# A change to a kernel

A Trainium2 kernel in raw Bass. Each change is traced through the code before it is run; then its result is given, and at the end why.

## The kernel

This version passes the check below. Parts that the changes do not touch are left out, as marked.

~~~python
from contextlib import ExitStack
import concourse.bass as bass
from concourse import mybir
F32 = mybir.dt.float32
F32R = mybir.dt.float32r
BF16 = mybir.dt.bfloat16
ALU = mybir.AluOpType
ACT = mybir.ActivationFunctionType
AX = mybir.AxisListType
P = 128
BATCH, SEQ, D = 4, 256, 256
T = BATCH * SEQ
KD = D // P
W = 512
NCH = KD * T // W
LAYERS = 4
# ... lines 17 to 23 left out
BLOCK, SUPER = 64, 32
FF0 = 704
ROWS12 = 2 * FF0 // P
NB = FF0 * D // BLOCK
NSB = NB // SUPER
COLS12 = ROWS12 * D
COLS3 = KD * FF0
F0_TILES = [(f * P, min(P, FF0 - f * P)) for f in range((FF0 + P - 1) // P)]
class Kit:
    def __init__(self, nc):
        self.nc, self.numbers = nc, []
    def numbered(self, name):
        self.numbers.append(self.nc.alloc_semaphore(name=name))
# ... lines 37 to 39 left out
def halves(ap):
    return ap.rearrange("p h t -> p (h t)")
def make_kept(nc, k, sb):
    k.X = sb("X", [P, KD, T], F32)
    k.XC = sb("XC", [P, KD, T], F32)
    k.ONES = sb("ONES", [P, P], F32)
    k.IDB = sb("IDB", [P, P], BF16)
# ... lines 47 to 139 stand in the diff
        if s.res is not None:
            act.wait_ge(s.res, n + 1)
        if n >= 2:
            act.wait_ge(s.xc, n - 1)
        act.activation(s.SG[:, n % 2], chunk(k.X[:], j), ACT.Sigmoid).then_inc(s.sig, 1)
# ... lines 145 to 151 left out
def cond_vector(v, k, s, par, acc=None, XH=None, XL=None):
# ... lines 153 to 171 left out
class Cond:
    def __init__(self, name, sb, sem, residual):
        self.SG = sb(f"SG_{name}", [P, 2, W], F32)
        self.res = sem(f"res_{name}") if residual else None
        self.sig = sem(f"sig_{name}")
        self.xc = sem(f"xc_{name}")
        self.xh = sem(f"xh_{name}")
        self.xl = sem(f"xl_{name}")
def layer0(nc, k, io):
    b12, b3 = COLS12 // BLOCK, COLS3 // BLOCK
    NPAIR = 2 * len(F0_TILES)
    NSTEP = len(NF4_FROM)
    RING = 3
    nb12, nb3 = -(-COLS12 // W), -(-COLS3 // W)
    with ExitStack() as ctx:
        def sb(name, shape, dt):
            return ctx.enter_context(nc.sbuf_tensor(name, shape, dt))
        def sem(name):
            return k.numbered(name)
        banks = k.banks
        half_banks = [b[:].bitcast(BF16) for b in banks]
# ... lines 193 to 198 stand in the diff
        tf = sb("tf", [P, BATCH], F32)
        dfac = sb("dfac", [P, BATCH], F32)
        ew = sb("ew", [P, LAYERS * KD], F32)
        base = sb("base", [P, LAYERS * KD], F32)
        WQ = sb("WQ", [P, COLS12 + COLS3], BF16)
# ... lines 204 to 212 left out
        q_d = sb("q_d", [NSB, 3, SUPER], BF16)
        q_sum = sb("q_sum", [NSB, 3], F32)
        q_mean = sb("q_mean", [P, 3], BF16)
        q_amax = sb("q_amax", [NSB, 3], F32)
        q_ra = sb("q_ra", [NSB, 3], F32)
# ... lines 218 to 238 stand in the diff
            return t.rearrange("p (b e) -> p b e", e=n)
        def spread(t, n):
            return t.rearrange("p (b o) -> p b o", o=1).to_broadcast([P, t.shape[1], n])
        block = ctx.enter_context(nc.Block())
        @block.sync
# ... lines 244 to 250 stand in the diff
                         blocks(bm[:, 0:b12], D // BLOCK)).then_inc(s_out, 16)
            sp.dma_start(scal_d[2 * NB:3 * NB].rearrange("(t p b) -> p t b", p=P, b=FF0 // BLOCK),
                         blocks(bm[:, b12:], FF0 // BLOCK)).then_inc(s_out, 16)
            sp.wait_ge(s_out, 32)
            sp.dma_start(q_s[:], scal_d.rearrange("(w p b) -> p w b", w=3, b=SUPER)).then_inc(s_in, 16)
            sp.wait_ge(qs, 12)
            sp.dma_start(deq_d.rearrange("(w p b) -> p w b", w=3, b=SUPER), q_d[:]).then_inc(d_out, 16)
# ... lines 258 to 260 left out
            sp.dma_start(blocks(dq[:, b12:], FF0 // BLOCK),
                         deq_d[2 * NB:3 * NB].rearrange("(t p b) -> p t b", p=P, b=FF0 // BLOCK)).then_inc(d_in, 16)
        @block.gpsimd
        def _(pool):
            pool.memset(k.IDB[:], 0.0).then_inc(zeroed, 1)
            pool.memset(k.IDF[:], 0.0).then_inc(zeroed, 1)
            pool.wait_ge(zeroed, 2)
            for m in (k.IDB, k.IDF):
# ... lines 269 to 284 stand in the diff
                          io["cond"].to_broadcast([P, BATCH * 64])).then_inc(ld_c, 16)
            act.dma_start(WU[:], io["wu"]).then_inc(ld_c, 16)
            act.wait_ge(factors, 1)
            act.activation(tf[:], tsum[:], ACT.Sigmoid).then_inc(small, 1)
            act.wait_ge(ld_c, 32)
            act.activation(ew[:].rearrange("p (l h) -> p l h", h=KD), WU[:, :, 0, :], ACT.Exp).then_inc(k.expo, 1)
            act.wait_ge(k.expo, 1)
# ... lines 292 to 297 stand in the diff
            for n, (b, at, cnt, h, t) in enumerate([(2, 0, 8, 0, 0), (3, 0, 3, 0, 8), (3, 3, 5, 1, 0), (4, 0, 6, 1, 5)]):
                act.wait_ge(turned, b - 1)
                act.activation(WT12[:, h, t * P:(t + cnt) * P], half_banks[b][:, at * P:(at + cnt) * P],
                               ACT.Copy).then_inc(wt, 1)
            act.wait_ge(turned, 4)
            act.activation(WT3[:, 0:4, :].rearrange("p f d -> p (f d)"), half_banks[5][:, 0:4 * D], ACT.Copy).then_inc(wt, 1)
# ... lines 304 to 309 stand in the diff
                act.wait_ge(hmul, q + 1)
                if q >= 4:
                    act.wait_ge(down0, q - 3)
                act.activation(HH[0:size, q % 4], H[0:size, q % 2], ACT.Copy).then_inc(hhi, 1)
            for q in range(NPAIR):
# ... lines 315 to 323 left out
        def _(v):
            v.wait_ge(ld_c, 32)
            v.tensor_reduce(tsum[:], COND[:], AX.X, ALU.add).then_inc(factors, 1)
            v.wait_ge(ld_w, 32)
            v.tensor_reduce(bm[:, 0:b12], blocks(W12, BLOCK), AX.X, ALU.max,
                            apply_absolute_value=True).then_inc(bmax, 1)
            v.tensor_reduce(bm[:, b12:], blocks(W3, BLOCK), AX.X, ALU.max,
                            apply_absolute_value=True).then_inc(bmax, 1)
            v.wait_ge(bmax, 2)
            v.reciprocal(rbm[:], bm[:]).then_inc(scaled, 1)
# ... lines 334 to 347 stand in the diff
            v.wait_ge(factors, 2)
# ... lines 349 to 359 stand in the diff
                    if n >= RING:
                        v.wait_ge(summed, n - RING + 1)
                    v.tensor_scalar(STEP[:, n % RING, 0:cols], SC[:, at:at + cols], NF4_FROM[i],
# ... lines 363 to 378 stand in the diff
            v.tensor_tensor(q_c[:], q_s[:], each(q_mean[0:NSB]), ALU.subtract).then_inc(qs, 1)
            v.wait_ge(qs, 3)
            v.tensor_reduce(q_amax[:], q_c[:], AX.X, ALU.max, apply_absolute_value=True).then_inc(qs, 1)
            v.wait_ge(qs, 4)
            v.reciprocal(q_ra[:], q_amax[:]).then_inc(qs, 1)
            v.wait_ge(qs, 5)
            v.tensor_scalar(q_f[:], q_ra[:], 128.0, None, ALU.mult).then_inc(qs, 1)
            v.wait_ge(qs, 6)
            v.reciprocal(q_rf[:], q_f[:]).then_inc(qs, 1)
            v.tensor_tensor(q_y[:], q_c[:], each(q_f[:]), ALU.mult).then_inc(qs, 1)
            v.wait_ge(qs, 8)
            v.tensor_scalar(q_r[:], q_y[:], ROUND, ROUND, ALU.add, ALU.subtract).then_inc(qs, 1)
            v.wait_ge(qs, 9)
            v.tensor_scalar(q_r[:], q_r[:], -128.0, 127.0, ALU.max, ALU.min).then_inc(qs, 1)
            v.wait_ge(qs, 10)
# ... lines 394 to 403 stand in the diff
            def dequant(at, cols, where):
                for i, c in enumerate(range(0, cols, W)):
                    w = min(W, cols - c)
                    v.scalar_tensor_tensor(blocks(WQ[:, at + c:at + c + w], BLOCK),
                                           blocks(where[i][:, 0:w], BLOCK), NF4_VALUES[0],
                                           spread(dq[:, (at + c) // BLOCK:(at + c + w) // BLOCK], BLOCK),
                                           ALU.add, ALU.mult).then_inc(quant, 1)
            v.wait_ge(summed, NSTEP)
# ... lines 412 to 428 stand in the diff
                if q >= 2:
                    v.wait_ge(hlo, q - 1)
                v.tensor_tensor(H[0:size, q % 2], S[0:size, q % 2], banks[2 * (q % 2) + 1][0:size],
# ... lines 432 to 444 stand in the diff
                    w = min(W, cols - c)
                    mm = pe.matmul(where[b][:, 0:w], k.IDB[:], STEP[:, n % RING, c:c + w],
                                   start=(i == 0), stop=(i == NSTEP - 1))
# ... lines 448 to 459 stand in the diff
                                  WQ[:, t * D + h * P:t * D + (h + 1) * P], k.IDB[:])
# ... lines 461 to 466 stand in the diff
                    mm = pe.transpose(half_banks[bank][0:size, (2 * at + h) * P:(2 * at + h + 1) * P],
                                      WQ[:, COLS12 + h * FF0 + f0:COLS12 + h * FF0 + f0 + size], k.IDB[:])
                if f in (3, len(F0_TILES) - 1):
# ... lines 470 to 483 left out
            def down(q):
# ... lines 485 to 488 left out
                for m in range(KD):
                    for part in (HH, HL):
                        mm = pe.matmul(acc[2 * m + n][:], WT3[0:size, f, m * P:(m + 1) * P], part[0:size, q % 4],
                                       start=(f == 0 and part is HH), stop=(f == len(F0_TILES) - 1 and part is HL))
                mm.then_inc(down0, 1)
            for q in range(NPAIR + 2):
                if q < NPAIR:
                    up(q)
# ... lines 497 to 511 stand in the diff
        self.NP = 2 * FT
        self.weights, self.routed_d = weights, routed_d
        self.X, self.XR = (XH, XL), XR or (XH, XL)
# ... lines 515 to 521 left out
        self.B = sb(f"B_{name}", [P, 2, W], F32)
        self.H = sb(f"H_{name}", [P, 2, W], F32)
        self.HH = sb(f"HH_{name}", [P, 4, W], F32R)
        self.HL = sb(f"HL_{name}", [P, 4, W], F32R)
# ... lines 526 to 539 left out
    def load_raw(self, sp, i, slot):
        if not isinstance(i, int) or i >= 2:
            sp.wait_ge(self.w_low, 3 * (i - 1))
        sp.dma_start(self.RAW[:, slot], self.weights[bass.ds(i, 1)].rearrange("e p c -> (e p) c")).then_inc(
            self.raw_in[slot], 16)
    def load_tw(self, sp, i, slot):
        if not isinstance(i, int) or i >= 2:
            sp.wait_ge(self.upped, self.NP * (i - 1))
        size = P // self.ROWS
        for a in range(self.ROWS):
            row = self.routed_d[bass.ds((i - 1) * self.ROWS + a, 1), :]
            sp.dma_start(self.TW[a * size:(a + 1) * size, slot], row.to_broadcast([size, T])).then_inc(
                self.tw_in[slot], 16)
# ... lines 553 to 562 stand in the diff
            act.wait_ge(self.down, self.NP * (i - 1))
        c = slice(part * self.GCOLS, (part + 1) * self.GCOLS)
        act.activation(self.WH[:, slot, c], self.RAW[:, slot, c], ACT.Copy).then_inc(self.w_high, 1)
# ... lines 566 to 570 left out
    def up_pair(self, pe, i, slot, p):
        q = self.NP * i + p
        f, n = p // 2, p % 2
        banks = self.k.banks
# ... lines 575 to 580 left out
        for o in range(2):
            passes = [(h, w, x) for h in range(KD) for w, x in
                      ((self.WH, high), (self.WH, low), (self.WL, high))]
            for s, (h, w, x) in enumerate(passes):
                at = o * self.GCOLS + (h * self.FT + f) * P
# ... lines 586 to 588 left out
    def down_pair(self, pe, i, u, slot, p, last=False):
# ... lines 590 to 596 left out
        for m in range(KD):
            passes = ((self.WH, self.HH), (self.WH, self.HL), (self.WL, self.HH))
            for s, (w, x) in enumerate(passes):
                at = 2 * self.GCOLS + (f * KD + m) * P
# ... lines 601 to 604 left out
    def tensor(self, pe, hook, ready=None):
        NP = self.NP
        def body(i, r, u):
            slot = 0 if u is None else (1 + u) % 2
            if ready is not None and u is not None:
                ready()
            for p in range(NP):
                self.up_pair(pe, i, slot, p)
                if u is None:
                    hook(p)
                if p >= LAG:
                    self.down_pair(pe, i, u, slot, p - LAG, last=(isinstance(i, int) and i == EXPERTS_RUN - 1))
                elif u is not None:
                    before = None if (isinstance(i, int) and i == 1) else 1 - u
                    self.down_pair(pe, i - 1, before, 1 - slot, NP - LAG + p)
# ... lines 620 to 622 left out
    def vector(self, v, gain=None, shared=None):
# ... lines 624 to 632 left out
        def body(i, r, u):
            slot = 0 if u is None else (1 + u) % 2
            if u is None:
                v.wait_ge(self.tw_one, 1)
            else:
                v.wait_ge(self.tw_in[slot], 16 * self.ROWS * (r + 1))
            for p in range(NP):
                q = NP * i + p
                n = p % 2
                tw = self.TW[:, slot, n * W:(n + 1) * W]
                v.wait_ge(self.gate_up, q + 1)
                free = not isinstance(i, int) or q >= 2
                if free:
                    v.wait_ge(self.hidden, q - 1)
                v.tensor_tensor(self.B[:, p % 2], self.k.banks[2 * (p % 2) + 1][:], tw, ALU.mult).then_inc(self.upped, 1)
                if p >= 1:
                    product(i, p - 1)
# ... lines 650 to 658 stand in the diff
        product(EXPERTS_RUN - 1, NP - 1)
    def scalar(self, act, shared=None):
# ... lines 661 to 667 left out
        def body(i, r, u):
            for p in range(NP):
                q = NP * i + p
                act.wait_ge(self.gate_up, q + 1)
                gate = self.k.banks[2 * (p % 2)][:]
                if not isinstance(i, int) or q >= 2:
                    act.wait_ge(self.hidden, q - 1)
                act.activation(self.S[:, p % 2], gate, ACT.Silu).then_inc(self.silu, 1)
                if p >= 1:
                    high(i, u, p - 1)
                elif u is not None:
                    high(i - 1, None if (isinstance(i, int) and i == 1) else 1 - u, NP - 1)
                if 1 <= p <= 3 and not (isinstance(i, int) and i == EXPERTS_RUN - 1):
                    slot = 1 if u is None else u
                    self.split_high(act, i + 1, 1 if u is None else r + 2, slot, p - 1)
                if p == NP - 1 and u is None and shared is not None:
                    shared()
        each_expert(act, body)
        high(EXPERTS_RUN - 1, 1, NP - 1)
    def gpsimd(self, pool, hook):
        NP = self.NP
        def low(i, u, p):
            q = NP * i + p
            pool.wait_ge(self.h_high, q + 1)
            r = self.ring(u, p)
            pool.tensor_tensor(self.HL[:, r], self.H[:, p % 2], self.HH[:, r].bitcast(F32),
                               ALU.subtract).then_inc(self.h_low, 1)
        def body(i, r, u):
            for p in range(NP):
                if p >= 1:
                    low(i, u, p - 1)
# ... lines 699 to 709 stand in the diff
def layer1(nc, k, io):
    NT = T // P
    with ExitStack() as ctx:
        def sb(name, shape, dt):
            return ctx.enter_context(nc.sbuf_tensor(name, shape, dt))
        def sem(name):
            return k.numbered(name)
        banks = k.banks
        XH = sb("XH1", [P, KD, T], F32R)
        XL = sb("XL1", [P, KD, T], F32R)
        RW = sb("RW1", [P, KD, E1], F32)
        PRIO = sb("PRIO1", [P, E1], F32)
        top = sb("top1", [P, NT], F32)
# ... lines 723 to 726 left out
        routed_d = nc.dram_tensor("routed1", (E1 + 1, T), F32).ap()
# ... lines 728 to 730 left out
        XSH = sb("XSH1", [P, KD, T], F32R)
        XSL = sb("XSL1", [P, KD, T], F32R)
        cond = Cond("l1", sb, sem, residual=True)
        ex = Experts(nc, k, "l1", sb, sem, 2, 1, io["l1_experts"], routed_d, XH, XL, (XSH, XSL))
        r_in, prio, logits, rt, sc, turned, rows, sent, s_in, xs, xsh, xsl = [
# ... lines 736 to 741 left out
        def _(sp):
# ... lines 743 to 748 left out
            sp.dma_start(SCORE[:], routed_d[E1:E1 + 1].to_broadcast([P, T])).then_inc(s_in, 16)
            ex.load_tw(sp, 1, 1)
            ex.load_rest(sp)
        @block.gpsimd
        def _(pool):
            for e in range(E1):
                pool.memset(PRIO[:, e:e + 1], float(E1 - e)).then_inc(prio, 1)
# ... lines 756 to 771 stand in the diff
            for part in range(3):
                ex.split_high(act, 0, 1, 0, part)
# ... lines 774 to 785 left out
        def _(v):
# ... lines 787 to 794 left out
            v.tensor_tensor(KEY[:], EQ[:], PRIO[:].rearrange("p (o e) -> p o e", o=1).to_broadcast([P, NT, E1]),
                            ALU.mult).then_inc(rt, 1)
            v.wait_ge(rt, 3)
# ... lines 798 to 805 stand in the diff
                    if n < NCH:
                        j = ORDER[n]
# ... lines 808 to 843 left out
        def sb(name, shape, dt):
            return ctx.enter_context(nc.sbuf_tensor(name, shape, dt))
        def sem(name):
            return k.numbered(name)
        banks = k.banks
# ... lines 849 to 1077 left out
HEADS, HD = 16, 128
GROUPS = HEADS // 2
GCOL = 512
EPS3 = 1e-6
class Norm:
    def __init__(self, name, sb, sem, XH, XL, HN, col):
        self.XH, self.XL, self.HN, self.col = XH, XL, HN, col
        self.SQ = sb(f"SQ_{name}", [P, KD, T], F32)
        self.ms = sb(f"ms_{name}", [P, T // P], F32)
        self.rt = sb(f"rt_{name}", [P, T // P], F32)
        self.rstd = sb(f"rstd_{name}", [P, T // P], F32)
        self.sq, self.sums, self.mean, self.root, self.rec, self.spread, self.xn, self.xh, self.xl = [
            sem(f"{n}_{name}") for n in "sq sums mean root rec spread xn xh xl".split()]
# ... lines 1091 to 1143 left out
    for step in PLAN:
# ... lines 1145 to 1162 left out
def layer3_attention(nc, k, io):
    scale = float(HD) ** -0.5
    with ExitStack() as ctx:
        def sb(name, shape, dt):
            return ctx.enter_context(nc.sbuf_tensor(name, shape, dt))
        def sem(name):
            return ctx.enter_context(nc.semaphore(name))
        banks = k.banks
        XH = sb("XH3", [P, KD, T], F32R)
        XL = sb("XL3", [P, KD, T], F32R)
        HN = sb("HN3", [P, KD, T], F32)
# ... lines 1174 to 1179 left out
        V = sb("V3", [P, T // P, 2 * HD], F32)
# ... lines 1181 to 1230 left out
        def _(pool):
# ... lines 1232 to 1236 left out
            def body(g, u, r):
                if not (isinstance(g, int) and g == GROUPS - 1):
                    split_low(pool, g + 1, 1 if u is None else u)
# ... lines 1240 to 1247 left out
        def _(act):
# ... lines 1249 to 1255 left out
            def body(g, u, r):
                for kind, n, at in steps_of(g):
# ... lines 1258 to 1262 left out
                    if kind == "S":
# ... lines 1264 to 1267 left out
                        for i, (a, b) in enumerate(((0, P), (P, 3 * P))):
                            act.activation(EX[:, s, a:b], banks[2 + s][:, a:b], ACT.Exp, bias=nm[:, s, i:i + 1],
                                           scale=scale, accum_out=rs[:, s, i:i + 1]).then_inc(expd, 1)
# ... lines 1271 to 1287 left out
        def _(v):
# ... lines 1289 to 1293 left out
            def body(g, u, r):
                for kind, n, to in steps_of(g):
                    s = n % 2
                    q = 8 * g + n
                    free = later(g) or n >= 2
# ... lines 1299 to 1317 left out
                    if kind == "A":
                        v.wait_ge(ah, q + 1)
                        at = (n // 4, slice((n % 4) * SEQ, (n % 4 + 1) * SEQ))
# ... lines 1321 to 1329 left out
        def _(pe):
            norm.tensor(pe, k)
            pe.wait_ge(mask, 2)
            def project(g, slot, n):
# ... lines 1334 to 1342 left out
                if 4 <= n < 8:
                    for t in (2 * (n - 4), 2 * (n - 4) + 1):
                        passes = [(h, x, w) for h in range(KD) for x, w in ((XH, WH), (XL, WH), (XH, WL))]
                        for i, (h, x, w) in enumerate(passes):
                            at = 2 * GCOL + h * 2 * HD
# ... lines 1348 to 1350 left out
                else:
# ... lines 1352 to 1354 left out
                    for i, (h, x, w) in enumerate(passes):
                        at = (c2 // 2) * GCOL + (h * 2 + head) * HD
# ... lines 1357 to 1359 left out
            def output(slot, n, heads):
                m, half = n // 2, n % 2
                for head in heads:
                    for i, (w, x) in enumerate(((WH, AH), (WH, AL), (WL, AH))):
                        at = 3 * GCOL + head * D + m * P
# ... lines 1365 to 1367 left out
            def body(g, u, r):
                slot = 0 if u is None else (1 + u) % 2
                last = isinstance(g, int) and g == GROUPS - 1
                for kind, n, to in steps_of(g):
                    s = n % 2
                    q = 8 * g + n
                    free = later(g) or n >= 2
                    if kind == "C":
                        project(to, slot if n >= 4 else 1 - slot, n)
                    if kind == "S":
# ... lines 1378 to 1381 left out
                        at = b * SEQ
# ... lines 1383 to 1420 left out
def layer3_experts(nc, k, io):
    NT = T // P
    with ExitStack() as ctx:
        def sb(name, shape, dt):
            return ctx.enter_context(nc.sbuf_tensor(name, shape, dt))
        def sem(name):
            return ctx.enter_context(nc.semaphore(name))
        banks = k.banks
        XH = sb("XH4", [P, KD, T], F32R)
        XL = sb("XL4", [P, KD, T], F32R)
        HN = sb("HN4", [P, KD, T], F32)
# ... lines 1432 to 1441 left out
        routed_d = nc.dram_tensor("routed4", (EXPERTS3, T), F32).ap()
        norm = Norm("l3b", sb, sem, XH, XL, HN, 1)
        ex = Experts(nc, k, "l4", sb, sem, 3, 2, io["l3_experts"], routed_d, XH, XL)
# ... lines 1445 to 1450 left out
        def _(sp):
# ... lines 1452 to 1458 left out
            ex.load_tw(sp, 1, 1)
            ex.load_rest(sp)
        @block.gpsimd
        def _(pool):
# ... lines 1463 to 1469 stand in the diff
            for part in range(3):
                ex.split_high(act, 0, 1, 0, part)
            norm.scalar(act, k)
# ... lines 1473 to 1531 left out
def store(nc, k, io):
    with ExitStack() as ctx:
        added = ctx.enter_context(nc.semaphore("added"))
        owned = ctx.enter_context(nc.semaphore("owned"))
        sent = ctx.enter_context(nc.semaphore("sent"))
# ... lines 1537 to 1553 left out
        k.banks = [kept.enter_context(nc.psum_tensor(f"bank{i}", [P, W], F32)) for i in range(8)]
# ... lines 1555 to 1564 left out
def kernel(**inputs):
# ... lines 1566 to 1617 left out
    io = {name: nc.dram_tensor(name, x.shape, mybir.dt.from_np(x.dtype), kind="ExternalInput").ap()
          for name, x in host.items()}
    io["out"] = nc.dram_tensor("out", (P, KD * T), F32, kind="ExternalOutput").ap()
# ... lines 1621 to 1624 left out
~~~

## The check

Each version is built for the chip and then run in the instruction-level simulator with its race detector on. The run must end, and the outputs must be finite and agree with the reference within bounds. A version can fail by a data race, a semaphore race, a deadlock, NaN or inf, wrong values, a read of memory that it has not written, or a refusal by the build. The simulator fills memory that was never written with NaN and refuses most reads of bytes that still belong to an earlier tile.

## Change 1, to the kernel above

~~~diff
--- before.py
+++ after.py
@@ -47,93 +47,102 @@
     k.IDF = sb("IDF", [P, P], F32)
 def make_gain(nc, k, sb, sem):
     k.V = sb("V", [P, KD, T], F32)
+    k.VG = k.V
     k.EK = sb("EK", [P, KD, T], F32)
+    k.EKV = sb("EKV", [P, KD, T], F32)
     k.EUK = {layer: sb(f"EUK{layer}", [P, KD, T], F32) for layer in (2, 3)}
     k.GAIN = sb("GAIN", [P, 2, KD, T], F32)
     k.DEC = sb("DEC", [P, LAYERS * KD * BATCH], F32)
-    k.GF = sb("GF", [P, LAYERS * KD * BATCH], F32)
-    k.DROW = sb("DROW", [P, W + 1], F32)
-    k.ONES255 = sb("ONES255", [P, SEQ], F32)
-    k.PRE = sb("PRE", [P, 2, 3, W], F32)
-    k.TOUCH = sb("TOUCH", [P, 1], F32)
-    k.EKW = sb("EKW", [P, W], F32)
-    k.NFW = sb("NFW", [P, W], F32)
-    k.NBW = sb("NBW", [P, W], F32)
-    k.DFW = sb("DFW", [P, W], F32)
-    k.DBW = sb("DBW", [P, W], F32)
+    k.GF = sb("GF", [P, BATCH], F32)
+    k.WV = sb("WV", [P, 2, W], F32)
+    k.NF, k.NB, k.DF, k.DB = [[sb(f"{n}0", [P, W], F32)] for n in ("NF", "NB", "DF", "DB")]
     k.expo = sem("expo")
-    k.g_pre = sem("g_pre")
+    k.g_vg = sem("g_vg")
+    k.g_ekv = sem("g_ekv")
+    k.g_w = sem("g_w")
     k.g_scan = sem("g_scan")
-    k.g_ek = sem("g_ek")
-    k.g_num = sem("g_num")
-    k.g_den = sem("g_den")
+    k.g_sum = sem("g_sum")
+    k.g_add = sem("g_add")
+    k.g_rec = sem("g_rec")
     k.g_done = sem("g_done")
 def chunk(t, j):
     return halves(t)[:, bass.ds(j * W, W)]
-def gain_pool_pre(pool, k, c, layer, j, slot, free=False):
-    if not free:
-        pool.wait_ge(k.g_done, 2 * (c - 1))
+SUMMED = NCH
+def gain_layer(c):
+    return c // NCH, c % NCH
+def gain_slot(c):
+    return c % 2 if c < SUMMED else 0
+def gain_pool(pool, k, c):
+    layer, j = gain_layer(c)
+    if c >= 2:
+        pool.wait_ge(k.g_done, c - 1)
     pool.wait_ge(k.expo, 4 + layer)
-    v, ek, euk = chunk(k.V[:], j), chunk(k.EK[:], j), chunk(k.EUK[layer][:], j)
-    pool.tensor_tensor(k.PRE[:, slot, 2, :], ek, v, ALU.mult).then_inc(k.g_pre, 1)
-    pool.tensor_tensor(k.PRE[:, slot, 0, :], euk, ek, ALU.subtract).then_inc(k.g_pre, 1)
-    pool.wait_ge(k.g_pre, 4 * c + 2)
-    pool.tensor_tensor(k.TOUCH[:], k.PRE[:, slot, 0, 0:1], k.PRE[:, slot, 0, 0:1], ALU.mult).then_inc(k.g_pre, 1)
-    pool.tensor_tensor(k.PRE[:, slot, 1, :], k.PRE[:, slot, 0, :], v, ALU.mult).then_inc(k.g_pre, 1)
-def gain_pool_num(pool, k, c, slot):
-    pool.wait_ge(k.g_scan, 2 * c + 2)
-    pool.tensor_tensor(k.NFW[:], k.NFW[:], k.NBW[:], ALU.add).then_inc(k.g_num, 1)
-    pool.wait_ge(k.g_num, 2 * c + 1)
-    pool.tensor_tensor(k.NFW[:], k.NFW[:], k.PRE[:, slot, 1, :], ALU.add).then_inc(k.g_num, 1)
+    pool.tensor_tensor(k.WV[:, c % 2], chunk(k.EUK[layer][:], j), chunk(k.VG[:], j), ALU.mult).then_inc(k.g_w, 1)
+def gain_tensor(pe, k, c, den, num):
+    layer, j = gain_layer(c)
+    slot = gain_slot(c)
+    if c >= 1:
+        pe.wait_ge(k.g_done, c)
+    pe.wait_ge(k.g_scan, 8 * c + 4)
+    pe.wait_ge(k.expo, 4 + layer)
+    pe.matmul(den[:], k.IDF[:], k.DF[slot][:], start=True, stop=False)
+    pe.matmul(den[:], k.IDF[:], k.DB[slot][:], start=False, stop=False)
+    pe.matmul(den[:], k.IDF[:], chunk(k.EUK[layer][:], j), start=False, stop=True).then_inc(k.g_sum, 1)
+    pe.wait_ge(k.g_scan, 8 * c + 8)
+    pe.wait_ge(k.g_w, c + 1)
+    pe.matmul(num[:], k.IDF[:], k.NF[slot][:], start=True, stop=False)
+    pe.matmul(num[:], k.IDF[:], k.NB[slot][:], start=False, stop=False)
+    pe.matmul(num[:], k.IDF[:], k.WV[:, c % 2], start=False, stop=True).then_inc(k.g_sum, 1)
 class GainVector:
-    def __init__(self, v, k, c, layer, par, j, slot, first=False, fixed=False):
-        self.v, self.k, self.c, self.par, self.j, self.slot, self.first, self.fixed = (
-            v, k, c, par, j, slot, first, fixed)
-        self.at = 2 * (layer * NCH + j)
-        self.ek = chunk(k.EK[:], j) if fixed else k.EKW[:]
-        self.fw, self.bw = k.DROW[:, 0:W], k.DROW[:, 1:W + 1][:, ::-1]
+    def __init__(self, v, k, c):
+        self.v, self.k, self.c, self.slot = v, k, c, gain_slot(c)
+        self.layer, self.j = gain_layer(c)
+        self.at = 2 * c
     def piece(self, n):
-        (self.numerator, self.denominator, self.first_reciprocal, self.quotient)[n]()
-    def whole(self):
-        for n in range(4):
-            self.piece(n)
-    def numerator(self):
+        (self.den_scans, self.num_scans, self.add, self.divide)[n]()
+    def both_ways(self, of, fw, bw):
+        v, k = self.v, self.k
+        for s in range(2):
+            at = self.j * W + s * SEQ
+            dec = k.DEC[:, self.at + s:self.at + s + 1]
+            v.tensor_tensor_scan(fw[:, s * SEQ:(s + 1) * SEQ], dec.to_broadcast([P, SEQ]),
+                                 halves(of[:])[:, at:at + SEQ], 0.0, ALU.mult, ALU.add).then_inc(k.g_scan, 1)
+            v.tensor_tensor_scan(bw[:, s * SEQ:(s + 1) * SEQ - 1][:, ::-1], halves(of[:])[:, at + 1:at + SEQ][:, ::-1],
+                                 dec.to_broadcast([P, SEQ - 1]), 0.0, ALU.add, ALU.mult).then_inc(k.g_scan, 1)
+    def den_scans(self):
         v, k, c = self.v, self.k, self.c
-        ekv = k.PRE[:, self.slot, 2, :]
-        if not self.first:
-            v.wait_ge(k.g_done, 2 * c)
-        if not self.fixed:
-            v.tensor_scalar(k.EKW[:], chunk(k.EK[:], self.j), 1.0, None, ALU.mult).then_inc(k.g_ek, 1)
-        for s in range(2):
-            v.tensor_scalar(k.DROW[:, s * SEQ + 1:(s + 1) * SEQ], k.ONES255[:, 0:SEQ - 1],
-                            k.DEC[:, bass.ds(self.at + s, 1)], None, ALU.mult).then_inc(k.g_ek, 1)
-        v.wait_ge(k.g_pre, 4 * c + 4)
-        v.wait_ge(k.g_ek, 2 * c + 2 if self.fixed else 3 * c + 3 - 2 * NCH)
-        v.tensor_tensor_scan(k.NFW[:], self.fw, ekv, 0.0, ALU.mult, ALU.add).then_inc(k.g_scan, 1)
-        v.tensor_tensor_scan(k.NBW[:, ::-1], self.bw, ekv[:, ::-1], 0.0, ALU.mult, ALU.add).then_inc(k.g_scan, 1)
-    def denominator(self):
-        v, k, c = self.v, self.k, self.c
-        v.tensor_tensor_scan(k.DFW[:], self.fw, self.ek, 0.0, ALU.mult, ALU.add).then_inc(k.g_den, 1)
-        v.tensor_tensor_scan(k.DBW[:, ::-1], self.bw, self.ek[:, ::-1], 0.0, ALU.mult, ALU.add).then_inc(k.g_den, 1)
-        v.wait_ge(k.g_den, 7 * c + 2)
-        v.tensor_tensor(k.DFW[:], k.DFW[:], k.DBW[:], ALU.add).then_inc(k.g_den, 1)
-    def first_reciprocal(self):
-        v, k, c = self.v, self.k, self.c
-        v.wait_ge(k.g_den, 7 * c + 3)
-        v.tensor_tensor(k.DFW[:], k.DFW[:], k.PRE[:, self.slot, 0, :], ALU.add).then_inc(k.g_den, 1)
-        v.wait_ge(k.g_den, 7 * c + 4)
-        v.tensor_scalar(k.DFW[:], k.DFW[:], 1e-8, None, ALU.max).then_inc(k.g_den, 1)
-        v.wait_ge(k.g_den, 7 * c + 5)
-        v.reciprocal(k.DFW[:, 0:SEQ], k.DFW[:, 0:SEQ]).then_inc(k.g_den, 1)
-    def quotient(self):
-        v, k, c = self.v, self.k, self.c
-        v.reciprocal(k.DFW[:, SEQ:W], k.DFW[:, SEQ:W]).then_inc(k.g_den, 1)
-        v.wait_ge(k.g_den, 7 * c + 7)
-        v.wait_ge(k.g_num, 2 * c + 2)
-        for s in range(2):
-            out = halves(k.GAIN[:, self.par])[:, bass.ds(self.j * W + s * SEQ, SEQ)]
-            v.scalar_tensor_tensor(out, k.NFW[:, s * SEQ:(s + 1) * SEQ], k.GF[:, bass.ds(self.at + s, 1)],
-                                   k.DFW[:, s * SEQ:(s + 1) * SEQ], ALU.mult, ALU.mult).then_inc(k.g_done, 1)
+        free = c - 1 if c < SUMMED else c
+        if free > 0:
+            v.wait_ge(k.g_done, free)
+        self.both_ways(k.EK, k.DF[self.slot], k.DB[self.slot])
+    def num_scans(self):
+        self.v.wait_ge(self.k.g_ekv, self.j + 1)
+        self.both_ways(self.k.EKV, self.k.NF[self.slot], self.k.NB[self.slot])
+    def add(self):
+        v, k, c, s = self.v, self.k, self.c, self.slot
+        n = 4 * (c - SUMMED)
+        v.wait_ge(k.g_scan, 8 * c + 8)
+        v.tensor_tensor(k.DF[s][:], k.DF[s][:], k.DB[s][:], ALU.add).then_inc(k.g_add, 1)
+        v.tensor_tensor(k.NF[s][:], k.NF[s][:], k.NB[s][:], ALU.add).then_inc(k.g_add, 1)
+        v.wait_ge(k.expo, 4 + self.layer)
+        v.wait_ge(k.g_add, n + 1)
+        v.tensor_tensor(k.DF[s][:], k.DF[s][:], chunk(k.EUK[self.layer][:], self.j), ALU.add).then_inc(k.g_add, 1)
+        v.wait_ge(k.g_w, c + 1)
+        v.wait_ge(k.g_add, n + 2)
+        v.tensor_tensor(k.NF[s][:], k.NF[s][:], k.WV[:, c % 2], ALU.add).then_inc(k.g_add, 1)
+    def divide(self, den=None, num=None):
+        v, k, c, s = self.v, self.k, self.c, self.slot
+        if den is None:
+            den, num = k.DF[s][:], k.NF[s][:]
+            v.wait_ge(k.g_add, 4 * (c - SUMMED) + 4)
+        else:
+            v.wait_ge(k.g_sum, 2 * c + 1)
+        v.reciprocal(k.DF[s][:], den).then_inc(k.g_rec, 1)
+        if c < SUMMED:
+            v.wait_ge(k.g_sum, 2 * c + 2)
+        v.wait_ge(k.g_rec, c + 1)
+        v.scalar_tensor_tensor(chunk(k.GAIN[:, self.layer % 2], self.j), k.DF[s][:], 1e8, num,
+                               ALU.min, ALU.mult).then_inc(k.g_done, 1)
 ORDER = [0, 2, 1, 3]
 def cond_scalar(act, k, s, XH=None):
     for n, j in enumerate(ORDER):
@@ -193,6 +202,8 @@
         acc = [banks[4 + j] for j in range(NCH)]
         for layer in (0, 1):
             k.EUK[layer] = sb(f"EUK{layer}", [P, KD, T], F32)
+        for name, pair in (("NF1", k.NF), ("NB1", k.NB), ("DF1", k.DF), ("DB1", k.DB)):
+            pair.append(sb(name, [P, W], F32))
         COND = sb("COND", [P, BATCH, 64], F32)
         WU = sb("WU", [P, LAYERS, 2, KD], F32)
         tsum = sb("tsum", [P, BATCH], F32)
@@ -218,21 +229,22 @@
         q_f = sb("q_f", [NSB, 3], BF16)
         q_rf = sb("q_rf", [NSB, 3], F32)
         SC = sb("SC", [P, COLS12 + COLS3], BF16)
-        STEP = sb("STEP", [P, RING, COLS12], BF16)
         WT12 = sb("WT12", [P, KD, ROWS12 * P + 64], F32R)
         WT3 = sb("WT3", [P, len(F0_TILES), D], F32R)
         XH = sb("XH0", [P, KD, T], F32R)
         XL = sb("XL0", [P, KD, T], F32R)
         S = sb("S0", [P, 2, W], F32)
         H = sb("H0", [P, 2, W], F32)
-        HH = sb("HH0", [P, 4, W], F32R)
-        HL = sb("HL0", [P, 4, W], F32R)
         scal_d = nc.dram_tensor("block_max", (3 * NB,), BF16).ap()
         deq_d = nc.dram_tensor("block_scale", (3 * NB,), BF16).ap()
         cond = Cond("l0", sb, sem, residual=False)
-        names = """ld_w ld_x ld_c zeroed consts bmax s_out s_in qs qmean d_out d_in scaled step summed quant
+        with nc.sbuf_tensor("STEP", [P, RING, COLS12], BF16) as STEP:
+            pass
+        HH = sb("HH0", [P, 4, W], F32R)
+        HL = sb("HL0", [P, 4, W], F32R)
+        names = """ld_w ld_v ld_x ld_c zeroed consts bmax s_out s_in qs qmean d_out d_in scaled step summed quant
             turned wt factors small capped gate_up silu0 hmul hhi hlo down0""".split()
-        (ld_w, ld_x, ld_c, zeroed, consts, bmax, s_out, s_in, qs, qmean, d_out, d_in, scaled, step, summed,
+        (ld_w, ld_v, ld_x, ld_c, zeroed, consts, bmax, s_out, s_in, qs, qmean, d_out, d_in, scaled, step, summed,
          quant, turned, wt, factors, small, capped, gate_up, silu0, hmul, hhi, hlo, down0) = [
             sem(n + "_0") for n in names]
         def blocks(t, n):
@@ -244,7 +256,7 @@
         def _(sp):
             sp.dma_start(W12, io["w12"].rearrange("p t d -> p (t d)")).then_inc(ld_w, 16)
             sp.dma_start(W3, io["w3"].rearrange("p t d -> p (t d)")).then_inc(ld_w, 16)
-            sp.dma_start(k.V[:], io["side"]).then_inc(ld_x, 16)
+            sp.dma_start(k.V[:], io["side"]).then_inc(ld_v, 16)
             sp.dma_start(k.X[:], io["x"]).then_inc(ld_x, 16)
             sp.wait_ge(bmax, 2)
             sp.dma_start(scal_d[0:2 * NB].rearrange("(t p b) -> p t b", p=P, b=D // BLOCK),
@@ -269,16 +281,16 @@
                 pool.affine_select(out=m[:], in_=m[:], compare_op=ALU.not_equal, fill=1.0, base=0,
                                    pattern=[[-1, P]], channel_multiplier=1).then_inc(consts, 1)
             pool.memset(k.ONES[:], 1.0).then_inc(consts, 1)
-            pool.memset(k.ONES255[:], 1.0).then_inc(consts, 1)
-            pool.memset(k.DROW[:], 0.0).then_inc(consts, 1)
+            for t in (*k.NB, *k.DB):
+                for s in range(2):
+                    pool.memset(t[:, (s + 1) * SEQ - 1:(s + 1) * SEQ], 0.0).then_inc(consts, 1)
             pool.memset(WT12[:, :, ROWS12 * P:].bitcast(F32), 0.0).then_inc(consts, 1)
-            pool.wait_ge(ld_x, 32)
-            gain_pool_pre(pool, k, 0, 0, 0, 0, free=True)
-            gain_pool_pre(pool, k, 1, 0, 1, 1, free=True)
+            pool.wait_ge(k.expo, 3)
+            pool.wait_ge(k.g_vg, BATCH)
+            for j in range(NCH):
+                pool.tensor_tensor(chunk(k.EKV[:], j), chunk(k.EK[:], j), chunk(k.VG[:], j), ALU.mult).then_inc(k.g_ekv, 1)
             for c in range(2 * NCH):
-                gain_pool_num(pool, k, c, c % 2)
-                if c + 2 < 2 * NCH:
-                    gain_pool_pre(pool, k, c + 2, (c + 2) // NCH, (c + 2) % NCH, c % 2)
+                gain_pool(pool, k, c)
         @block.scalar
         def _(act):
             act.dma_start(COND[:].rearrange("p b c -> p (b c)"),
@@ -292,6 +304,11 @@
             act.activation(base[:], ew[:], ACT.Exp, scale=-1.0).then_inc(k.expo, 1)
             act.wait_ge(capped, 1)
             act.activation(halves(k.EK[:]), halves(k.EK[:]), ACT.Exp).then_inc(k.expo, 1)
+            act.wait_ge(factors, 3 + BATCH)
+            act.wait_ge(capped, 1 + KD * LAYERS)
+            for b in range(BATCH):
+                t = slice(b * SEQ, (b + 1) * SEQ)
+                act.activation(k.VG[:, :, t], k.V[:, :, t], ACT.Copy, scale=k.GF[:, b:b + 1]).then_inc(k.g_vg, 1)
             for l in range(LAYERS):
                 act.wait_ge(capped, 1 + KD * (l + 1))
                 act.activation(halves(k.EUK[l][:]), halves(k.EUK[l][:]), ACT.Exp).then_inc(k.expo, 1)
@@ -304,6 +321,7 @@
             act.wait_ge(turned, 5)
             act.activation(WT3[:, 4, :], half_banks[7][:, 0:D], ACT.Copy).then_inc(wt, 1)
             act.activation(WT3[0:64, 5, :], half_banks[7][0:64, D:2 * D], ACT.Copy).then_inc(wt, 1)
+            act.wait_ge(ld_x, 16)
             cond_scalar(act, k, cond, XH)
             def high(q):
                 size = F0_TILES[q // 2][1]
@@ -334,14 +352,14 @@
             v.wait_ge(scaled, 1)
             v.tensor_tensor(blocks(SC[:, 0:COLS12], BLOCK), blocks(W12, BLOCK),
                             spread(rbm[:, 0:b12], BLOCK), ALU.mult).then_inc(scaled, 1)
-            v.wait_ge(ld_x, 32)
+            v.wait_ge(ld_v, 16)
             v.tensor_scalar(halves(k.EK[:]), halves(k.V[:]), 30.0, None, ALU.min).then_inc(capped, 1)
             def caps(layers):
                 for l in layers:
                     for h in range(KD):
                         v.tensor_scalar(k.EUK[l][:, h], k.V[:, h], WU[:, l, 1, h:h + 1], 30.0,
                                         ALU.add, ALU.min).then_inc(capped, 1)
-            caps([0])
+            caps(range(LAYERS))
             v.wait_ge(small, 1)
             v.wait_ge(k.expo, 2)
             v.tensor_scalar(dfac[:], tf[:], 0.5, 0.5, ALU.mult, ALU.add).then_inc(factors, 1)
@@ -349,11 +367,13 @@
             for b in range(BATCH):
                 v.tensor_scalar(k.DEC[:].rearrange("p (a b) -> p a b", b=BATCH)[:, :, b], base[:],
                                 dfac[:, b:b + 1], None, ALU.mult).then_inc(factors, 1)
-            v.tensor_scalar(k.GF[:].rearrange("p (a b) -> p a b", b=BATCH),
-                            tf[:].rearrange("p (o b) -> p o b", o=1).to_broadcast([P, LAYERS * KD, BATCH]),
-                            0.2, 0.8, ALU.mult, ALU.add).then_inc(factors, 1)
-            def gain(c):
-                GainVector(v, k, c, 0, 0, c, c % 2, first=(c == 0), fixed=True).whole()
+            v.tensor_scalar(k.GF[:], tf[:], 0.2, 0.8, ALU.mult, ALU.add).then_inc(factors, 1)
+            def scans(c):
+                g = GainVector(v, k, c)
+                g.den_scans()
+                g.num_scans()
+            def divide(c):
+                GainVector(v, k, c).divide(banks[6][:], banks[7][:])
             def steps(at, cols, n0, lo, hi):
                 for i in range(lo, hi):
                     n = n0 + i
@@ -363,16 +383,15 @@
                                     NF4_VALUES[i + 1] - NF4_VALUES[i], ALU.is_ge, ALU.mult).then_inc(step, 1)
             v.wait_ge(scaled, 2)
             steps(0, COLS12, 0, 0, 5)
-            caps([1, 2])
+            v.wait_ge(k.expo, 3)
             v.wait_ge(factors, 3 + BATCH)
-            v.wait_ge(consts, 5)
-            gain(0)
+            scans(0)
             steps(0, COLS12, 0, 5, 8)
-            caps([3])
+            divide(0)
             v.wait_ge(s_in, 16)
             v.tensor_reduce(q_sum[:], q_s[:], AX.X, ALU.add).then_inc(qs, 1)
             v.wait_ge(qmean, 1)
-            v.tensor_scalar(q_mean[:], banks[7][:, 0:3], 1.0 / NB, None, ALU.mult).then_inc(qs, 1)
+            v.tensor_scalar(q_mean[:], banks[6][:, 0:3], 1.0 / NB, None, ALU.mult).then_inc(qs, 1)
             def each(t):
                 return t.rearrange("p (w o) -> p w o", o=1).to_broadcast([NSB, 3, SUPER])
             v.wait_ge(qs, 2)
@@ -394,10 +413,13 @@
             v.tensor_tensor(q_z[:], q_r[:], each(q_rf[:]), ALU.mult).then_inc(qs, 1)
             v.wait_ge(qs, 11)
             v.tensor_tensor(q_d[:], q_z[:], each(q_mean[0:NSB]), ALU.add).then_inc(qs, 1)
-            gain(1)
-            steps(0, COLS12, 0, 8, 12)
-            gain(2)
-            steps(0, COLS12, 0, 12, NSTEP)
+            scans(1)
+            steps(0, COLS12, 0, 8, 11)
+            divide(1)
+            scans(2)
+            steps(0, COLS12, 0, 11, NSTEP)
+            divide(2)
+            scans(3)
             v.tensor_tensor(blocks(SC[:, COLS12:], BLOCK), blocks(W3, BLOCK),
                             spread(rbm[:, b12:], BLOCK), ALU.mult).then_inc(scaled, 1)
             v.wait_ge(scaled, 3)
@@ -412,17 +434,19 @@
             v.wait_ge(d_in, 32)
             dequant(0, COLS12, banks[0:nb12])
             steps(COLS12, COLS3, NSTEP, 0, 5)
-            gain(3)
+            divide(3)
             steps(COLS12, COLS3, NSTEP, 5, NSTEP)
             v.wait_ge(summed, 2 * NSTEP)
-            dequant(COLS12, COLS3, [banks[6], banks[0], banks[1]])
-            v.wait_ge(k.g_done, 2 * NCH)
+            dequant(COLS12, COLS3, [banks[5], banks[0], banks[1]])
+            v.wait_ge(k.g_done, NCH)
             cond_vector(v, k, cond, 0, None, XH, XL)
             def low(q):
                 size = F0_TILES[q // 2][1]
                 v.wait_ge(hhi, q + 1)
                 v.tensor_tensor(HL[0:size, q % 4], H[0:size, q % 2], HH[0:size, q % 4].bitcast(F32),
                                 ALU.subtract).then_inc(hlo, 1)
+            def gain_piece(n):
+                GainVector(v, k, NCH + n // 4).piece(n % 4)
             for q in range(NPAIR):
                 size = F0_TILES[q // 2][1]
                 v.wait_ge(silu0, q + 1)
@@ -432,13 +456,15 @@
                                 ALU.mult).then_inc(hmul, 1)
                 if q >= 1:
                     low(q - 1)
-                if q % 3 == 1:
-                    c = NCH + q // 3
-                    GainVector(v, k, c, 1, 1, c - NCH, c % 2, fixed=True).whole()
+                if q < 4 * NCH - NPAIR:
+                    gain_piece(2 * q)
+                    gain_piece(2 * q + 1)
+                else:
+                    gain_piece(q + 4 * NCH - NPAIR)
             low(NPAIR - 1)
         @block.tensor
         def _(pe):
-            pe.wait_ge(consts, 4)
+            pe.wait_ge(consts, 12)
             def sum_steps(n, cols, where, i):
                 pe.wait_ge(step, n + 1)
                 for b, c in enumerate(range(0, cols, W)):
@@ -448,12 +474,20 @@
                 mm.then_inc(summed, 1)
             for i in range(NSTEP):
                 sum_steps(i, COLS12, banks, i)
+                if i == 4:
+                    gain_tensor(pe, k, 0, banks[6], banks[7])
                 if i == 7:
                     pe.wait_ge(qs, 1)
-                    pe.matmul(banks[7][:, 0:3], k.ONES[0:NSB], q_sum[:], start=True, stop=True).then_inc(qmean, 1)
+                    pe.wait_ge(k.g_done, 1)
+                    pe.matmul(banks[6][:, 0:3], k.ONES[0:NSB], q_sum[:], start=True, stop=True).then_inc(qmean, 1)
+                    pe.wait_ge(qs, 2)
+                    gain_tensor(pe, k, 1, banks[6], banks[7])
+                if i == 10:
+                    gain_tensor(pe, k, 2, banks[6], banks[7])
+            gain_tensor(pe, k, 3, banks[6], banks[7])
             pe.wait_ge(quant, nb12)
             for i in range(NSTEP):
-                sum_steps(NSTEP + i, COLS3, [banks[6], banks[0], banks[1]], i)
+                sum_steps(NSTEP + i, COLS3, [banks[5], banks[0], banks[1]], i)
             for idx in range(KD * ROWS12):
                 h, t = idx // ROWS12, idx % ROWS12
                 mm = pe.transpose(half_banks[2 + idx // 8][:, (idx % 8) * P:(idx % 8 + 1) * P],
@@ -461,6 +495,7 @@
                 if idx % 8 == 7 or idx == KD * ROWS12 - 1:
                     mm.then_inc(turned, 1)
             pe.wait_ge(quant, nb12 + nb3)
+            pe.wait_ge(k.g_done, NCH)
             for f, (f0, size) in enumerate(F0_TILES):
                 bank, at = (5, f) if f < 4 else (7, f - 4)
                 for h in range(KD):
@@ -497,15 +532,11 @@
                 if q >= 2:
                     down(q - 2)
 EXPERTS_RUN = 9
-LOOPS = 3
 LAG = 2
 def each_expert(eng, body):
     body(0, 0, None)
-    with eng.Fori(0, LOOPS) as r:
-        for u in range(2):
-            body(2 * r + (1 + u), r, u)
-    for u in range(2):
-        body(2 * LOOPS + 1 + u, LOOPS, u)
+    for i in range(1, EXPERTS_RUN):
+        body(i, (i - 1) // 2, (i - 1) % 2)
 class Experts:
     def __init__(self, nc, k, name, sb, sem, FT, ROWS, weights, routed_d, XH, XL, XR=None):
         self.k, self.FT, self.ROWS = k, FT, ROWS
@@ -553,10 +584,9 @@
     def load_rest(self, sp):
         self.load_raw(sp, 2, 0)
         self.load_tw(sp, 2, 0)
-        with sp.Fori(0, LOOPS) as r:
-            for u in range(2):
-                self.load_raw(sp, 2 * r + (3 + u), (1 + u) % 2)
-                self.load_tw(sp, 2 * r + (3 + u), (1 + u) % 2)
+        for i in range(3, EXPERTS_RUN):
+            self.load_raw(sp, i, i % 2)
+            self.load_tw(sp, i, i % 2)
     def split_high(self, act, i, count, slot, part):
         act.wait_ge(self.raw_in[slot], 16 * count)
         if not isinstance(i, int) or i >= 2:
@@ -650,9 +680,7 @@
                 elif u is not None:
                     product(i - 1, NP - 1)
                 if gain is not None and u is not None:
-                    if p == 0:
-                        work = gain(r, u)
-                    work.piece(p)
+                    gain(i, p)
                 if p == NP - 1 and u is None and shared is not None:
                     shared()
         each_expert(v, body)
@@ -699,11 +727,11 @@
                 elif u is not None:
                     low(i - 1, None if (isinstance(i, int) and i == 1) else 1 - u, NP - 1)
                 if p == 1:
-                    hook(r, u, 0)
+                    hook(i, 0)
                 if 1 <= p <= 3 and not (isinstance(i, int) and i == EXPERTS_RUN - 1):
                     self.split_low(pool, i + 1, 1 if u is None else u, p - 1)
                 if p == NP - 1:
-                    hook(r, u, 1)
+                    hook(i, 1)
         each_expert(pool, body)
         low(EXPERTS_RUN - 1, 1, NP - 1)
 E1 = 8
@@ -756,16 +784,9 @@
             pool.memset(ex.TW[:, 0], 1.0).then_inc(ex.tw_one, 1)
             for part in range(3):
                 ex.split_low(pool, 0, 0, part)
-            def gains(r, u, stage):
-                if stage == 0:
-                    if u is not None:
-                        gain_pool_num(pool, k, 2 * NCH + 2 * r + u, u)
-                elif u is None:
-                    gain_pool_pre(pool, k, 2 * NCH, 2, 0, 0, free=True)
-                elif u == 0:
-                    gain_pool_pre(pool, k, 2 * NCH + 2 * r + 1, 3, r, 1, free=True)
-                elif not isinstance(r, int):
-                    gain_pool_pre(pool, k, 2 * NCH + 2 * r + 2, 2, r + 1, 0, free=True)
+            def gains(i, stage):
+                if stage == 0 and i >= 1:
+                    gain_pool(pool, k, 2 * NCH + i - 1)
             ex.gpsimd(pool, gains)
         @block.scalar
         def _(act):
@@ -798,8 +819,8 @@
             v.tensor_reduce(kmax[:], KEY[:], AX.X, ALU.max).then_inc(rt, 1)
             v.wait_ge(rt, 4)
             v.tensor_tensor(TOKW[:, :, 0:E1], KEY[:], each(kmax[:]), ALU.is_equal).then_inc(rt, 1)
-            def gains(r, u):
-                return GainVector(v, k, 2 * NCH + 2 * r + u, 2 + u, u, r, u)
+            def gains(i, p):
+                GainVector(v, k, 2 * NCH + i - 1).piece(p)
             def scored():
                 v.wait_ge(s_in, 16)
                 for n in range(NCH + 1):
@@ -1463,7 +1484,7 @@
             pool.memset(ex.TW[:, 0], 1.0).then_inc(ex.tw_one, 1)
             for part in range(3):
                 ex.split_low(pool, 0, 0, part)
-            ex.gpsimd(pool, lambda r, u, stage: None)
+            ex.gpsimd(pool, lambda i, stage: None)
         @block.scalar
         def _(act):
             norm.squares(act, k)
~~~

### Trace

1. Hunks in order.
- make_gain: VG aliases V; EKV, WV and the NF/NB/DF/DB lists are added; PRE, DROW, ONES255 and the FW/BW buffers go; g_* semaphores are renamed.
- Gain functions: new gain_pool, gain_tensor and GainVector; g_done rises once per c, not twice.
- layer0 buffers: second NF/NB/DF/DB slot; STEP is allocated and freed before HH and HL.
- Loads: V moves to ld_v, X alone on ld_x.
- Pool: zeros last columns of NB/DB, makes EKV, runs gain_pool for c 0..7.
- ACT: scales V by GF in place; waits ld_x before cond.
- DVE: all caps early; scans and divides interleaved with steps; q_mean reads bank 6; W3 sums move to bank 5; 16 pieces in the up loop.
- PE: consts 12, gain_tensor at i=4, 7, 10 and after the loop; g_done NCH before the WT3 transposes.
- Experts: Fori is unrolled; gain and hook take i.

2. Is the scan arithmetic the same? Old: both scans inclusive, plus EUK−EK. New forward is `dec*state + of`, inclusive. New backward applies ADD then MULT, so bw[t] = (of[t+1]+state)*dec, exclusive, over 255 columns. Their sum plus EUK equals the old sum. Column 255 of each half is zeroed by Pool. The old max(den, 1e-8) becomes min(1/den, 1e8), equivalent for the positive sums here. GF is per batch and is folded into VG, which enters both EKV and WV, so the numerator carries it once. DEC index 2c+s = 8·layer+2j+s matches the (l, h, b) layout.

3. Are the zero columns ordered before use? consts counts 2 affine_selects, 1 ONES, 8 small memsets, 1 WT12: 12. `pe.wait_ge(consts, 12)` takes them all. DVE first reads these columns in `add` at c=4, after g_sum waits on PE, which passed consts. The backward scans write only columns 0..254 of each half, disjoint from the memsets.

4. Can scaling V in place race with the caps or read an unready GF? capped rises 1 + 2·4 = 9, and ACT waits `1 + KD * LAYERS` = 9. factors: tsum 1, dfac 2, four DEC to 6, GF 7; ACT waits 3+BATCH = 7. DVE needs only small and expo 2 before that, both earlier on ACT, so no cycle. The EK activation (expo 3) also precedes that wait. Pool takes `k.g_vg` ≥ 4 and expo 3 before EKV. A [P,1] scale is an operand ACTIVATE takes, by the Trainium skill on ScalarE; whether the builder restricts Copy is not shown.

5. X now has only ld_x 16. ACT waits it before cond_scalar. The printed DVE path no longer waits for X, but cond_vector's start is left out; SG, which it consumes, comes from ACT's X read through sig. The order is carried if that unchanged code waits sig before touching X.

6. PE/DVE interleaving, RING 3. Steps 0..4 need summed up to 2. scans(0) then gives g_scan 8; PE after i=4 has summed 5 and runs gain 0 on banks 6 and 7. Step 7 needs summed 5, already signalled. divide(0) waits g_sum 1 and 2, then g_done is 1. PE at i=7 waits qs 1 and g_done 1, writes bank 6 and signals qmean; `pe.wait_ge(qs, 2)` holds gain 1 until bank 6 has been read. DVE runs through the q chain to scans(1), g_scan 16; steps 8..10 need summed at most 8, which is met. Closed without a cycle to here.

7. Continue. divide(1) gives g_done 2, scans(2) needs only 1. Step 13 needs summed 11, signalled before gain 2; gain 2 needs scans(2) and g_done 2, both earlier on DVE. Later steps follow PE's i=11 onward. divide(2) gives 3; scans(3) needs 2. PE's gain 3 needs g_done 3 and scans(3); divide(3) is not needed by it. The W3 step n=18 needs summed 16, which PE reaches after gain 3 and quant nb12; DVE has issued the W12 dequant already. No cycle.

8. Are PSUM banks ever shared? COLS12 = 2816 takes banks 0..5; COLS3 = 1408 takes 5, 0, 1 after quant 6. The W12 transposes use 2..4. WT3 uses 5 after quant 9 and 7 after g_done 4, past divide(3). acc bank 6 comes later on PE than the same wait. Reciprocal reads bank 6 while PE may write bank 7: different banks. Each DVE gain instruction has at most one PSUM tensor input.

9. Slots. den_scans at c=2 waits g_done 1, so slot 0's last divide is over; c=3 waits 2; c=4 and later wait c on slot 0 alone. WV[c%2] waits g_done c−1, so user c−2 has finished. g_add base 4(c−4): the adds wait n+1 and n+2, divide n+4. These match. NF1 and its siblings are touched only for c<4, inside layer0.

10. STEP under HH/HL: STEP is 3·2816·2 = 16896 bytes, HH+HL 16384, and no SBUF allocation follows. Can HH be written while PE reads STEP? ACT waits hmul, DVE reaches that after `summed` ≥ 2·NSTEP, which is PE's last STEP read. HL follows on DVE behind the same wait. HH and HL are written with `0:size` before PE reads `0:size`. The builder object outlives its scope, but instructions carry the address.

11. Layer0 pieces: q 0..3 take 0..7, q 4..11 take 8..15, so c 4..7 complete. Pool's c=5 waits g_done 4; DVE add(5) waits g_w 6; the divide of c=4 precedes on DVE. cond_vector waits g_done 4 for GAIN[0].

12. Experts: i=1..8 gives r=(i−1)//2, u=(i−1)%2; TW slot i%2 equals (1+u)%2. At i=3, r=1, the tw wait is for two loads of slot 1, namely experts 1 and 3. The raw count r+2 at i=1 is 2: experts 0 and 2. NP=4, so pieces 0..3 run each expert, c=8..15. Pool posts g_w for c=8 at p=1 and DVE needs it at p=2; Pool c=9 at i=2 waits g_done 8, completed by DVE at i=1, p=3. No cycle. GAIN[1] is rewritten from i=5, after layer1's conditioning, which runs before i=0. Every printed LOOPS use is removed; left-out uses, and left-out waits on g_done with old counts, cannot be seen.

13. Space: the kept part loses about 25.7 KB and gains about 20.5 KB; layer0 adds 8192 bytes but recovers 16384 by the overlap. No growth.

14. No fault follows from the printed lines. The riskiest new access is PE's WT3 write to bank 7 behind divide(3), closed by `pe.wait_ge(k.g_done, NCH)`; next is HH over STEP, closed by `v.wait_ge(summed, 2 * NSTEP)`. The forecast is a pass, with some doubt left for unseen lines.

Verdict before the run: it passes the check (chance of passing: 77 in 100).

### Result

The version passed the check. It also gave the right result on a Trainium2 chip.

## Why change 1 passed

A near version was refused by the build:

~~~text
AssertionError: ran out of SBUF while allocating tensor HH_l1 (dt.float32r[128, 4, 512]); need 8192B, have 5632B (base=223712, top=229344)
  line 1576, in build: layer1(nc, k, io)
  line 758, in layer1: ex = Experts(nc, k, "l1", sb, sem, 2, 1, io["l1_experts"], routed_d, XH, XL, (XSH, XSL))
  line 551, in __init__: self.HH = sb(f"HH_{name}", [P, 4, W], F32R)
  line 738, in sb: return ctx.enter_context(nc.sbuf_tensor(name, shape, dt))
~~~

From that version to this one (the hunks that bear on the fault; 7 others are left out):

~~~diff
--- before.py
+++ after.py
@@ -48,5 +48,5 @@
 def make_gain(nc, k, sb, sem):
     k.V = sb("V", [P, KD, T], F32)
-    k.VG = sb("VG", [P, KD, T], F32)
+    k.VG = k.V
     k.EK = sb("EK", [P, KD, T], F32)
     k.EKV = sb("EKV", [P, KD, T], F32)
@@ -56,8 +56,5 @@
     k.GF = sb("GF", [P, BATCH], F32)
     k.WV = sb("WV", [P, 2, W], F32)
-    k.NF = sb("NF", [P, 2, W], F32)
-    k.NB = sb("NB", [P, 2, W], F32)
-    k.DF = sb("DF", [P, 2, W], F32)
-    k.DB = sb("DB", [P, 2, W], F32)
+    k.NF, k.NB, k.DF, k.DB = [[sb(f"{n}0", [P, W], F32)] for n in ("NF", "NB", "DF", "DB")]
     k.expo = sem("expo")
     k.g_vg = sem("g_vg")
@@ -74,4 +71,6 @@
 def gain_layer(c):
     return c // NCH, c % NCH
+def gain_slot(c):
+    return c % 2 if c < SUMMED else 0
 def gain_pool(pool, k, c):
     layer, j = gain_layer(c)
@@ -113,34 +112,35 @@
     def den_scans(self):
         v, k, c = self.v, self.k, self.c
-        if c >= 2:
-            v.wait_ge(k.g_done, c - 1)
-        self.both_ways(k.EK, k.DF[:, self.slot], k.DB[:, self.slot])
+        free = c - 1 if c < SUMMED else c
+        if free > 0:
+            v.wait_ge(k.g_done, free)
+        self.both_ways(k.EK, k.DF[self.slot], k.DB[self.slot])
     def num_scans(self):
         self.v.wait_ge(self.k.g_ekv, self.j + 1)
-        self.both_ways(self.k.EKV, self.k.NF[:, self.slot], self.k.NB[:, self.slot])
+        self.both_ways(self.k.EKV, self.k.NF[self.slot], self.k.NB[self.slot])
     def add(self):
         v, k, c, s = self.v, self.k, self.c, self.slot
         n = 4 * (c - SUMMED)
         v.wait_ge(k.g_scan, 8 * c + 8)
-        v.tensor_tensor(k.DF[:, s], k.DF[:, s], k.DB[:, s], ALU.add).then_inc(k.g_add, 1)
-        v.tensor_tensor(k.NF[:, s], k.NF[:, s], k.NB[:, s], ALU.add).then_inc(k.g_add, 1)
+        v.tensor_tensor(k.DF[s][:], k.DF[s][:], k.DB[s][:], ALU.add).then_inc(k.g_add, 1)
+        v.tensor_tensor(k.NF[s][:], k.NF[s][:], k.NB[s][:], ALU.add).then_inc(k.g_add, 1)
         v.wait_ge(k.expo, 4 + self.layer)
         v.wait_ge(k.g_add, n + 1)
-        v.tensor_tensor(k.DF[:, s], k.DF[:, s], chunk(k.EUK[self.layer][:], self.j), ALU.add).then_inc(k.g_add, 1)
+        v.tensor_tensor(k.DF[s][:], k.DF[s][:], chunk(k.EUK[self.layer][:], self.j), ALU.add).then_inc(k.g_add, 1)
         v.wait_ge(k.g_w, c + 1)
         v.wait_ge(k.g_add, n + 2)
-        v.tensor_tensor(k.NF[:, s], k.NF[:, s], k.WV[:, s], ALU.add).then_inc(k.g_add, 1)
+        v.tensor_tensor(k.NF[s][:], k.NF[s][:], k.WV[:, c % 2], ALU.add).then_inc(k.g_add, 1)
     def divide(self, den=None, num=None):
         v, k, c, s = self.v, self.k, self.c, self.slot
         if den is None:
-            den, num = k.DF[:, s], k.NF[:, s]
+            den, num = k.DF[s][:], k.NF[s][:]
             v.wait_ge(k.g_add, 4 * (c - SUMMED) + 4)
         else:
             v.wait_ge(k.g_sum, 2 * c + 1)
-        v.reciprocal(k.DF[:, s], den).then_inc(k.g_rec, 1)
+        v.reciprocal(k.DF[s][:], den).then_inc(k.g_rec, 1)
         if c < SUMMED:
             v.wait_ge(k.g_sum, 2 * c + 2)
         v.wait_ge(k.g_rec, c + 1)
-        v.scalar_tensor_tensor(chunk(k.GAIN[:, self.layer % 2], self.j), k.DF[:, s], 1e8, num,
+        v.scalar_tensor_tensor(chunk(k.GAIN[:, self.layer % 2], self.j), k.DF[s][:], 1e8, num,
                                ALU.min, ALU.mult).then_inc(k.g_done, 1)
 ORDER = [0, 2, 1, 3]
@@ -203,4 +203,6 @@
         for layer in (0, 1):
             k.EUK[layer] = sb(f"EUK{layer}", [P, KD, T], F32)
+        for name, pair in (("NF1", k.NF), ("NB1", k.NB), ("DF1", k.DF), ("DB1", k.DB)):
+            pair.append(sb(name, [P, W], F32))
         COND = sb("COND", [P, BATCH, 64], F32)
         WU = sb("WU", [P, LAYERS, 2, KD], F32)
@@ -279,7 +282,7 @@
                                    pattern=[[-1, P]], channel_multiplier=1).then_inc(consts, 1)
             pool.memset(k.ONES[:], 1.0).then_inc(consts, 1)
-            for t in (k.NB, k.DB):
+            for t in (*k.NB, *k.DB):
                 for s in range(2):
-                    pool.memset(t[:, :, (s + 1) * SEQ - 1:(s + 1) * SEQ], 0.0).then_inc(consts, 1)
+                    pool.memset(t[:, (s + 1) * SEQ - 1:(s + 1) * SEQ], 0.0).then_inc(consts, 1)
             pool.memset(WT12[:, :, ROWS12 * P:].bitcast(F32), 0.0).then_inc(consts, 1)
             pool.wait_ge(k.expo, 3)
@@ -303,4 +306,5 @@
             act.activation(halves(k.EK[:]), halves(k.EK[:]), ACT.Exp).then_inc(k.expo, 1)
             act.wait_ge(factors, 3 + BATCH)
+            act.wait_ge(capped, 1 + KD * LAYERS)
             for b in range(BATCH):
                 t = slice(b * SEQ, (b + 1) * SEQ)
@@ -355,5 +360,5 @@
                         v.tensor_scalar(k.EUK[l][:, h], k.V[:, h], WU[:, l, 1, h:h + 1], 30.0,
                                         ALU.add, ALU.min).then_inc(capped, 1)
-            caps([0])
+            caps(range(LAYERS))
             v.wait_ge(small, 1)
             v.wait_ge(k.expo, 2)
@@ -384,5 +389,4 @@
             steps(0, COLS12, 0, 5, 8)
             divide(0)
-            caps([1, 2, 3])
             v.wait_ge(s_in, 16)
             v.tensor_reduce(q_sum[:], q_s[:], AX.X, ALU.add).then_inc(qs, 1)
~~~

The easiest place to break was SBUF space in layer1. The message gives the rule: `HH_l1` needs 8192 bytes and 5632 remain (229344 − 223712), so it is 2560 short. `HL_l1` needs another 8192.

The buffers from `make_gain` are live alongside layer1's. The near version kept a separate `VG` ([P, KD, T] F32, 8192 bytes) and four two-slot buffers of 4096 bytes. Here `k.VG = k.V` saves 8192, and `k.NF, k.NB, k.DF, k.DB = [[sb(f"{n}0", [P, W], F32)] ...` saves 4 × 2048 = 8192. The second slots live only in layer0's scope. By this count 5632 + 16384 = 22016 bytes stand before `HH_l1`, and 5632 after `HL_l1`.

Both savings carry a hazard, which the code closes. Scaling V in place must follow every cap that reads raw V: `caps(range(LAYERS))` runs early and `act.wait_ge(capped, 1 + KD * LAYERS)` waits for all 9 increments. With one slot left, `gain_slot` returns 0 from c = 4, and `free = c - 1 if c < SUMMED else c` makes each scan from there on wait for the preceding divide. Dropping either wait is not run.

The trace in hindsight. Step 13 decided the space: 25736 bytes removed against 20496 added in the kept part, so layer1 starts about 5240 lower than in the version before the change. Steps 4 and 9 closed the aliasing and the single slot.

Step 12 is false in "waits g_done 8, completed by DVE at i=1, p=3": g_done rises once per c, so c = 0..7 bring 8 in layer0; that divide is c = 8 and brings 9. No cycle follows either way. Step 9's "touched only for c<4" omits Pool's memsets of NB1 and DB1.

Step 5 rested on the left-out start of `cond_vector`, step 7 on NSTEP being 15, which is not printed. The pass settles the doubts of steps 5 and 14 for the simulated run; the reported chip run gave the right result too.

To carry over. When kept buffers are added or enlarged, sum them in bytes against the later layers that must share SBUF with them; when space is regained by aliasing or by dropping a slot, check that every reader of the old contents is waited for before the overwrite.
